# A change to a kernel

A Trainium2 kernel in raw Bass. Each change is traced through the code before it is run; then its result is given, and at the end why.

## The inputs

From the reference program:

~~~python
kernel_name = 'mk_macaron_d1_jaxref_r8_2dbc9f'
~~~

The reference program's inputs, by name, type and shape:

~~~text
L0_attn_q: float32 [2, 512, 512]
L0_attn_w_qkv: float32 [6144, 512]
L0_attn_w_dense: float32 [512, 4096]
L0_ffn_gate_w: float32 [16, 512]
L0_ffn_w_gate_up: float32 [16, 256, 512]
L0_ffn_w_down: float32 [16, 512, 128]
L0_ffn_shared_w_gate_up: float32 [1024, 512]
L0_ffn_shared_w_down: float32 [512, 512]
~~~

## The kernel

This version passes the check below. Parts that the changes do not touch are left out, as marked.

~~~python
from contextlib import ExitStack
from collections import namedtuple
import concourse.bass as bass
from concourse import mybir
F32 = mybir.dt.float32
F32R = mybir.dt.float32r
U32 = mybir.dt.uint32
I32 = mybir.dt.int32
ALU = mybir.AluOpType
ACT = mybir.ActivationFunctionType
AX_X = mybir.AxisListType.X
P = 128
BATCH, SEQ, HID = 2, 512, 512
TOK = BATCH * SEQ
TT = TOK // P
HC = HID // P
NEXP, INTER = 16, 128
NSH = 4
HALF = TT // BATCH
SLOTS = NSH * BATCH
BEFORE = 4
TILES = (2 * TOK + NEXP * (P - 1)) // P
WORDS = TILES // 4 + 1
EARLY_TILES = 7
LOADED_HALF = NEXP // 2 * 16
ROUNDED = 12582912.0
DOWN_ORDER = (0, 1, 2, 3, 4, 6, 5, 7)
DOWN_AT = {s: DOWN_ORDER.index(s) for s in DOWN_ORDER}
EARLY = (1, 8)
RING = 4
GU = HC * 2 * INTER
FRONT = 2 * INTER
FW = GU + HID
KV, G, D = 8, 4, 128
ST = SEQ // P
SCORE_SCALE = float(D) ** -0.5
MASKED = -1.0e30
EPS = 1e-5
TRI = [P * i * (i + 1) // 2 for i in range(ST + 1)]
COL = [0, 512, 896, 1152]
PARTS = ((0, 0), (0, 1), (1, 0))
PRODUCTS = ("a11", "s2", "s3", "a22", "a12", "s1", "s4")
WEIGHT = {"a11": "b11", "s2": "t2", "s3": "t3", "a22": "t4", "a12": "b21", "s1": "t1", "s4": "b22"}
BLOCK = {"a11": (0, 0), "s2": (0, 1), "s3": (1, 1), "a22": (1, 0), "a12": (0, 0), "s1": (1, 1), "s4": (0, 1)}
FRESH = ("a11", "a12", "s1")
NP = len(PRODUCTS)
LEFT = ("a11", "a12", "a22", "s2", "s1", "s3", "s4")
RIGHT = ("b11", "t2", "t3", "t1", "t4", "b21", "b22")
SUMS = ("s3", "s1", "s2", "s4")
DONE = (-8, -7, -5, -3, -1, 0, 2, 4)
LAST = ("a11", "a12", "s2", "s1", "s3", "s4", "a22")
AHEAD_TILES = (2, 3)
LAST_BANK = {"a11": 3, "s2": 3, "s3": 3, "a22": 3, "a12": 2, "s1": 5, "s4": 5}
def build(nc, x_in, ffn_w, gate_w, wq, wkv, wd, out):
    keep = ExitStack()
    with keep:
        def sb(name, shape, dt, stack=keep):
            return stack.enter_context(nc.sbuf_tensor(name, shape, dt))
        def pair(name, shape, stack=keep):
            return [sb(f"{name}_hi", shape, F32R, stack), sb(f"{name}_lo", shape, F32R, stack)]
        def sem(name):
            return keep.enter_context(nc.semaphore(name))
        def sems(prefix, names):
            return namedtuple("Sems", names)(*[sem(f"{prefix}_{n}") for n in names.split()])
        bank = [keep.enter_context(nc.psum_tensor(f"bank{i}", [P, 512], F32)) for i in range(8)]
# ... lines 66 to 145 left out
            def left_block(i, parities):
                block = pair(f"left0_{i}_{len(parities)}{parities[0]}", [P, 2 * P], st)
                for b in parities:
                    left0[b][i] = block
# ... lines 150 to 173 left out
        x_rows = nc.dram_tensor("x_rows", [TILES * P, HID], F32).ap()
        y_rows = nc.dram_tensor("y_rows", [TILES * P, HID], F32).ap()
        loaded = sems("loaded", "x0 x1 x2 x3 gate q kv d")
        consts = sems("consts", "mem ident below earlier counts fold ranks zero causal0 causal")
        NORMS = 3
# ... lines 179 to 183 left out
        once = sems("once", "gate_hi gate_lo cleared")
        ffn = [sems(f"ffn{n}", "gu_hi gu_lo dn_hi dn_lo g_mm u_mm silu mul act_hi act_lo d_mm added")
               for n in range(2)]
        moe = [sems(f"moe{n}", "weights x_mm x_out gu_mm silu mul h_mm h_out y_mm y_out added")
# ... lines 188 to 195 left out
        def wait(eng, s, value):
            if isinstance(value, int) and value <= 0:
                return
            eng.wait_ge(s, value)
# ... lines 200 to 202 left out
        def ab_of(s):
            return ab[0 if s == SLOTS - 1 else s % 2]
        def down_weights(e):
            return wdn_late if e == NSH - 1 else wdn
        def norm_bank(n, t):
            if n == 1:
                return t
            return 1 if (n, t) == (2, 1) else 4 + t % 4
        def copies(n, k, count):
            return 16 * (n * len(range(k, TILES, RING)) + count)
        def places(eng, it, loads=False):
            word = eng.value_load(tile_w[0:1, bass.ds(it, 1)], min_val=0, max_val=NEXP ** (RING + 2) - 1)
            at = [(word >> 4 * k & NEXP - 1) * FW for k in range(RING + 2)]
            if not loads:
                return at, None
            return at, [((word >> 4 * k + 3 & 1) + 1) * LOADED_HALF for k in range(RING + 2)]
        def tile_steps(step):
            for j in range(TILES + 1):
                step(j // RING, j % RING)
        def next_word(it, k):
            return k == RING - 1 and it < TILES // RING
        def exists(s, first, last):
            return first <= s <= last if isinstance(s, int) else True
        def att_slots(eng, slot):
            for k in range(8):
                slot(0, k)
            with eng.Fori(1, KV - 1) as g:
                for k in range(8):
                    slot(g, k)
            for k in range(8 + 1):
                slot(KV - 1, k)
        def att_tail(slot, first, last):
            for k in range(8 + first, 8 + last + 1):
                slot(KV - 1, k)
        UNITS = KV * BATCH * G
# ... lines 238 to 250 left out
        def quad_of(g, k):
            return 2 * g + (k - 5) // 4
        def left(i, head_pair, b):
            return left1[i] if head_pair else left0[b][i]
        def last_read(i, g, k, head_pair):
            quad = 2 * g + (k - 1) // 4
            b = (k - 1) // 4 % 2
            back = 1 if head_pair or left0[0][i] is left0[1][i] else 2
            return NP * (quad - back) + PRODUCTS.index(i) + 1
        def evacuated(g, k):
            quad, r = 2 * g + k // 4, k % 4
            if r == 0:
                return att.left_lo, 2 * NP * (quad - 1) + NP + 1
            if r == 1:
                return att.left_sum, 2 * len(SUMS) * quad
            if r == 2:
                return att.left_lo, 2 * NP * quad + 1
            return att.left_sum, 2 * len(SUMS) * quad + len(SUMS)
        PROJ_AHEAD = 4
        QPOS = (0, 1, 3, 5)
        def qpos(u, r, among=QPOS):
            return r if isinstance(u, int) and u >= UNITS - G else among[r]
        XPOS = (None, 2, 4, 6)
        def first_cuts(cut, first=0, last=2 + G):
            flat = "p c d -> p (c d)"
            for n, (w, raw) in enumerate([(wks, raw_kv[:, 0]), (wvs, raw_kv[:, 1])]
                                         + [(wqs[r], raw_q[:, r]) for r in range(G)]):
                if first <= n < last:
                    cut(w[0][:].rearrange(flat), w[1][:].rearrange(flat), raw.rearrange(flat), n + 1)
        def cuts(g, k, cut):
            flat = "p c d -> p (c d)"
            base = 6 + 6 * g
            if exists(8 * g + k, 0, UNITS - 9):
                if k == 3:
                    cut(wks[0][:].rearrange(flat), wks[1][:].rearrange(flat), raw_kv[:, 0].rearrange(flat), base + 1)
                    cut(wvs[0][:].rearrange(flat), wvs[1][:].rearrange(flat), raw_kv[:, 1].rearrange(flat), base + 2)
                if 4 <= k <= 7:
                    r = k - 4
                    cut(wqs[r][0][:].rearrange(flat), wqs[r][1][:].rearrange(flat), raw_q[:, r].rearrange(flat),
                        base + 3 + r)
        @block.sync
        def _(sp):
            xv = x_in.rearrange("(t p) h -> p t h", p=P)
            def load_x(pair_at):
                s = (loaded.x0, loaded.x1, loaded.x2, loaded.x3)[pair_at]
                part = slice(2 * pair_at, 2 * pair_at + 2)
                sp.dma_start(x[:, part, :], xv[:, part, :]).then_inc(s, 16)
            def load_shared(n, e):
                f = ffn[n]
                if e >= 2:
                    sp.wait_ge(f.dn_hi, e - 1)
                    sp.wait_ge(f.dn_lo, e - 1)
                sp.dma_start(raw_w[e % 2][:], ffn_w[NEXP + e]).then_inc(raw_loaded[e % 2], 16)
            def load_tile(n, it, k):
                j = 4 * it + k
                wait(sp, moe[n].x_mm, j - RING + 1)
                sp.dma_start(xn[:, k, :], x_rows[bass.ds(j * P, P), :]).then_inc(tile_in[k], 16)
            def store_tile(n, it, k):
                j = 4 * it + k
                sp.wait_ge(moe[n].y_out, j + 1)
                sp.dma_start(y_rows[bass.ds(j * P, P), :], xn[:, RING + k, :]).then_inc(tile_out[k], 16)
# ... lines 312 to 330 left out
                def load_expert(e):
                    sp.dma_start(experts[:, e * FW:(e + 1) * FW], ffn_w[e]).then_inc(moe[n].weights, 16)
# ... lines 333 to 387 left out
            for t in range(TT):
                sp.wait_ge(ffn[1].added, HALF * BEFORE + t + 1)
                sp.dma_start(out[t * P:(t + 1) * P, :], x[:, t, :]).then_inc(stored, 16)
            sp.wait_ge(stored, TT * 16)
        @block.gpsimd
        def _(pool):
# ... lines 394 to 401 left out
            nc.gpsimd.affine_select(out=ident[:], in_=ident[:], compare_op=ALU.not_equal, fill=1.0, base=0,
                                    pattern=[[-1, P]], channel_multiplier=1).then_inc(consts.ident, 1)
            nc.gpsimd.affine_select(out=below_f, in_=below_f, compare_op=ALU.is_gt, fill=0.0, base=0,
                                    pattern=[[1, P]], channel_multiplier=-1).then_inc(consts.below, 1)
            nc.gpsimd.affine_select(out=earlier[:], in_=earlier[:], compare_op=ALU.is_gt, fill=0.0, base=0,
                                    pattern=[[1, NEXP], [-1, NEXP]], channel_multiplier=0).then_inc(consts.earlier, 1)
            for m in range(2):
                wait(pool, consts.fold, m)
                nc.gpsimd.affine_select(out=fold[:], in_=fold[:], compare_op=ALU.not_equal, fill=1.0, base=-m * NEXP,
                                        pattern=[[-1, NEXP]], channel_multiplier=1).then_inc(consts.fold, 1)
            nc.gpsimd.tensor_copy(counts[:], counts_i[:]).then_inc(consts.counts, 1)
            def low_gu(n, e):
                pool.wait_ge(ffn[n].gu_hi, e + 1)
                nc.gpsimd.tensor_tensor(wgu[1][:].rearrange("p c k i -> p (c k i)"), raw_w[e % 2][:, 0:GU],
                                        wgu[0][:].bitcast(F32).rearrange("p c k i -> p (c k i)"),
                                        ALU.subtract).then_inc(ffn[n].gu_lo, 1)
            def low_dn(n, e):
                pool.wait_ge(ffn[n].dn_hi, e + 1)
                nc.gpsimd.tensor_tensor(wdn[1][:], raw_w[e % 2][:, GU:FW], wdn[0][:].bitcast(F32),
                                        ALU.subtract).then_inc(ffn[n].dn_lo, 1)
            def routed(n):
                base = n * TILES
                def back(par, at, count):
                    pool.wait_ge(tile_part.back_hi, base + count)
                    nc.gpsimd.tensor_tensor(tback[par][1][:], experts[:, bass.ds(at + FRONT, GU - FRONT)],
                                            tback[par][0][:].bitcast(F32),
                                            ALU.subtract).then_inc(tile_part.back_lo, 1)
                def step(it, k):
                    nonlocal at
                    j, par = 4 * it + k, k % 2
                    if j <= TILES - 2:
                        back(1 - par, at[k + 2], j + 2)
                    if next_word(it, k):
                        at, _ = places(pool, it + 1)
                pool.wait_ge(route[n].table, 1)
                at, _ = places(pool, 0)
                back(0, at[1], 1)
                low_dn(n, BEFORE // 2)
                tile_steps(step)
            def feed_forward(n):
                if n == 1:
                    low_gu(n, 0)
                pool.wait_ge(route[n].rows, 1)
                if n == 0:
                    pool.wait_ge(once.cleared, 16)
                for t in range(TT):
                    for m in range(2):
                        nc.gpsimd.indirect_dma_start(
                            out=x_rows, out_offset=bass.IndirectOffsetOnAxis(ap=rows[:, t, m:m + 1], axis=0),
                            in_=xn[:, t, :], in_offset=None).then_inc(route[n].scattered, 16)
                routed(n)
                for k in range(RING):
                    pool.wait_ge(tile_out[k], copies(n + 1, k, 0))
                pool.wait_ge(moe[n].y_mm, TILES)
                for t in range(TT):
                    for m in range(2):
                        nc.gpsimd.indirect_dma_start(
                            out=yg[:, t, m, :], out_offset=None, in_=y_rows,
                            in_offset=bass.IndirectOffsetOnAxis(ap=rows[:, t, m:m + 1], axis=0)
                        ).then_inc(gathered[t], 16)
                    if n == 0 and t == HALF + 1:
                        pool.wait_ge(moe[n].added, 2 * HALF)
                        first_cuts(low_part, 0, G)
            def slot(g, k):
                u = 8 * g + k
                r = k % 4
                if exists(u, 0, UNITS - 1):
                    for i in (3, 2, 0, 1):
                        if i == 3:
                            wait(pool, att.inv, u + 1)
                        s = sp_[k % 2][:, TRI[i]:TRI[i + 1]]
                        nc.gpsimd.tensor_tensor(s, s, pinv[k % 2][:, i:i + 1].to_broadcast([P, P * (i + 1)]),
                                                ALU.mult).then_inc(att.normed, 1)
                if 2 <= k <= 6:
                    rights(g, k)
                cuts(g, k, low_part)
            def rights(g, k):
                def low(i):
                    n = RIGHT.index(i)
                    pool.wait_ge(att.right_hi, NP * g + n + 1)
                    if i in ("t1", "t2", "t3", "t4"):
                        pool.wait_ge(att.right_sum, 4 * g + ("t1", "t3", "t2", "t4").index(i) + 1)
                    nc.gpsimd.tensor_tensor(right[i][1][:], raw_b[i], right[i][0][:].bitcast(F32),
                                            ALU.subtract).then_inc(att.right_lo, 1)
                def combined(i, a, b):
                    nc.gpsimd.tensor_tensor(raw_b[i], raw_b[a], raw_b[b], ALU.subtract).then_inc(att.right_sum, 1)
# ... lines 488 to 504 left out
            def low_part(hi, lo, raw, count):
                wait(pool, att.w_hi, count)
                nc.gpsimd.tensor_tensor(lo, raw, hi.bitcast(F32), ALU.subtract).then_inc(att.w_lo, 1)
            feed_forward(0)
            pool.wait_ge(ffn[0].act_lo, SLOTS)
            first_cuts(low_part, G)
            nc.gpsimd.memset(causal[:], 0.0).then_inc(consts.causal0, 1)
# ... lines 512 to 517 left out
        def _(act):
            def roots(n, h):
                act.wait_ge(norm[n].var, 2 * h + 1 if n == 2 else h + 1)
                part = slice(HALF * h, HALF * h + HALF)
                nc.scalar.activation(root[:, part], rvar[:, part], ACT.Sqrt).then_inc(norm[n].root, 1)
            def scaled(n, h):
                act.wait_ge(norm[n].var, 2 * h + 2)
                for t in range(HALF * h, HALF * h + HALF):
                    nc.scalar.activation(xn[:, t, :], x[:, t, :], ACT.Identity, bias=newt[:, t:t + 1],
                                         scale=rstd[:, t:t + 1]).then_inc(norm[n].mul, 1)
            def turned_norm(n, h):
                for t in range(HALF * h, HALF * h + HALF):
                    act.wait_ge(norm[n].transposed, t + 1)
                    nc.scalar.activation(xnT[0][:, :, t * P:(t + 1) * P],
                                         bank[norm_bank(n, t)][:].rearrange("p (c t) -> p c t", c=HC),
                                         ACT.Copy).then_inc(norm[n].hi, 1)
            def router(n):
                for b in range(BATCH):
                    act.wait_ge(route[n].logits, b + 1)
                    nc.scalar.activation(logT[b], bank[1 + 2 * b][0:2 * NEXP, :],
                                         ACT.Copy).then_inc(route[n].out, 1)
            def weigh(n):
                act.wait_ge(route[n].sub, 1)
                nc.scalar.activation(ratio[:], below_top[:], ACT.Exp).then_inc(route[n].exp, 1)
            def cut_gu(n, e):
                f = ffn[n]
                act.wait_ge(raw_loaded[e % 2], 16 * (n * NSH // 2 + e // 2 + 1))
                wait(act, f.u_mm, 2 * e)
                nc.scalar.activation(wgu[0][:].rearrange("p c k i -> p (c k i)"), raw_w[e % 2][:, 0:GU],
                                     ACT.Copy).then_inc(f.gu_hi, 1)
            def cut_dn(n, e):
                f = ffn[n]
                if e < NSH - 1:
                    wait(act, f.d_mm, 4 * 2 * e)
                nc.scalar.activation(down_weights(e)[0][:], raw_w[e % 2][:, GU:FW], ACT.Copy).then_inc(f.dn_hi, 1)
            def gate(n, s):
                f = ffn[n]
                act.wait_ge(f.g_mm, s + 1)
                wait(act, f.act_lo, s - 1)
                if s == 1:
                    act.wait_ge(route[n].turned, 1)
                nc.scalar.activation(sg[s % 2][:], bank[s % 2][:], ACT.Silu).then_inc(f.silu, 1)
            def high(n, s):
                f = ffn[n]
                act.wait_ge(f.mul, s + 1)
                wait(act, f.d_mm, 4 * (s - 1))
                nc.scalar.activation(ab_of(s)[0][:], sg[s % 2][:], ACT.Copy).then_inc(f.act_hi, 1)
            def shared(n, first, last):
                for s in range(first, last):
                    gate(n, s)
                    if s % 2 and s // 2 + 1 < NSH:
                        cut_gu(n, s // 2 + 1)
                    if s == SLOTS - 3:
                        cut_dn(n, NSH - 1)
                    high(n, s)
                    if s == 2:
                        cut_dn(n, 1)
            def routed(n):
                m = moe[n]
                base = n * TILES
                def turned(par, count):
                    act.wait_ge(m.x_mm, count)
                    nc.scalar.activation(xT[par][0][:].rearrange("p c t -> p (c t)"), bank[2 + par][:],
                                         ACT.Copy).then_inc(m.x_out, 1)
                def front(at):
                    nc.scalar.activation(tfront[0][:], experts[:, bass.ds(at, FRONT)],
                                         ACT.Copy).then_inc(tile_part.front_hi, 1)
                def back(par, at, there):
                    act.wait_ge(m.weights, there)
                    nc.scalar.activation(tback[par][0][:], experts[:, bass.ds(at + FRONT, GU - FRONT)],
                                         ACT.Copy).then_inc(tile_part.back_hi, 1)
                def step(it, k):
                    nonlocal at, there
                    j, par = 4 * it + k, k % 2
                    if j <= TILES - 2:
                        back(1 - par, at[k + 2], there[k + 2] if n == 0 and j < EARLY_TILES else 2 * LOADED_HALF)
                    if j <= TILES - 2:
                        turned(1 - par, j + 2)
                    if j >= 1:
                        act.wait_ge(m.h_mm, j)
                        nc.scalar.activation(hT[:], bank[4 + 1 - par][:, 0:P],
                                             ACT.Copy).then_inc(m.h_out, 1)
                    if j <= TILES - 2:
                        act.wait_ge(tile_part.front_mm, base + j + 1)
                        front(at[k + 2])
                    if next_word(it, k):
                        at, there = places(act, it + 1, loads=True)
                    if exists(j, 0, TILES - 1):
                        act.wait_ge(m.gu_mm, j + 1)
                        nc.scalar.activation(ht[:], bank[par][:, 0:INTER], ACT.Silu).then_inc(m.silu, 1)
                act.wait_ge(route[n].table, 1)
                at, there = places(act, 0, loads=True)
                back(0, at[1], there[1] if n == 0 else 2 * LOADED_HALF)
                act.wait_ge(ffn[n].dn_lo, BEFORE // 2)
                front(at[1])
                turned(0, 1)
                cut_dn(n, BEFORE // 2)
                tile_steps(step)
            def high_part(hi, lo, raw, count):
                nc.scalar.activation(hi, raw, ACT.Copy).then_inc(att.w_hi, 1)
            def attention():
                def high_parts(g, k):
                    u = 8 * g + k
                    if k == 3 and exists(u, 0, UNITS - 9):
                        act.wait_ge(loaded.kv, 16 * (g + 2))
                        act.wait_ge(att.proj_mm, PROJ_AHEAD + 7 * (2 * g) + XPOS[2] + 1)
                    if 4 <= k <= 7 and exists(u, 0, UNITS - 9):
                        act.wait_ge(loaded.q, 16 * (g + 2))
                        act.wait_ge(att.proj_mm, PROJ_AHEAD + 7 * (2 * g + (k - 1) // 4) + QPOS[(k - 1) % 4] + 1)
                    for i in {2: ("b11",), 3: ("t2", "t3"), 4: ("t1",), 5: ("t4", "b21"), 6: ("b22",)}.get(k, ()):
                        right_hi(g, i)
                    cuts(g, k, high_part)
                def right_hi(g, i):
                    if i == "b11":
                        act.wait_ge(loaded.d, 16 * (g + 1))
                    if i in ("t1", "t2", "t3", "t4"):
                        act.wait_ge(att.right_sum, 4 * g + ("t1", "t3", "t2", "t4").index(i) + 1)
                    used = {w: n for n, w in enumerate(WEIGHT[p] for p in PRODUCTS)}[i]
                    wait(act, att.o_mm, NP * (2 * g - 1) + used + 1)
                    nc.scalar.activation(right[i][0][:], raw_b[i], ACT.Copy).then_inc(att.right_hi, 1)
                def left_hi(g, k, i, src):
                    head_pair, b = ((k - 1) // 2) % 2, (k - 1) // 4 % 2
                    quad = 2 * g + (k - 1) // 4
                    if i in SUMS:
                        act.wait_ge(att.left_sum, len(SUMS) * (2 * quad + head_pair) + SUMS.index(i) + 1)
                    wait(act, att.o_mm, last_read(i, g, k, head_pair))
                    nc.scalar.activation(left(i, head_pair, b)[0][:], src, ACT.Copy).then_inc(att.left_hi, 1)
                def heads(g, k):
                    u = 8 * g + k
                    act.wait_ge(att.pv_mm, u)
                    if k % 2:
                        wait(act, att.left_lo, NP * (4 * g + k // 2))
                        nc.scalar.activation(first_o[:], bank[1][:], ACT.Copy)
                        left_hi(g, k, "a11", bank[1][:, 0:2 * P])
# ... lines 652 to 657 left out
                def turned_hi(u, n, lo_col, hi_col, b):
                    act.wait_ge(att.t_mm, 3 * u + n + 1)
                    if n == 0:
                        wait(act, att.pv_mm, u)
                    if n == 2:
                        nc.scalar.activation(pT_last[:], bank[b][:, hi_col - lo_col:hi_col - lo_col + P], ACT.Copy)
                    nc.scalar.activation(pT[0][:, lo_col:hi_col], bank[b][:, 0:hi_col - lo_col],
                                         ACT.Copy).then_inc(att.t_hi, 1)
                def query(src):
                    nc.scalar.activation(q_first[:], src[:, 0:P], ACT.Copy)
                    nc.scalar.activation(qT[0][:, P:], src[:, P:], ACT.Copy).then_inc(att.proj_hi, 1)
                def key(b):
                    nc.scalar.activation(k_first[b][:], bank[0][:, 0:P], ACT.Copy)
                    nc.scalar.activation(kT[b][0][:], bank[0][:], ACT.Copy).then_inc(att.proj_hi, 1)
                def value(b):
                    nc.scalar.activation(v_last[b][:], bank[0][:, 3 * P:], ACT.Copy)
                    nc.scalar.activation(vv[b][0][:, 0:3, :].rearrange("p c d -> p (c d)"), bank[0][:, 0:3 * P],
                                         ACT.Copy).then_inc(att.proj_hi, 1)
# ... lines 676 to 728 left out
            def feed_forward(n):
                if n == 0:
                    roots(2 * n, 0)
                if n == 1:
                    turned_norm(2 * n, 0)
                    act.wait_ge(att.o_mm, NP * (2 * KV - 1) + 1)
                cut_gu(n, 0)
                if n == 0:
                    turned_norm(2 * n, 0)
                if n == 0:
                    act.wait_ge(loaded.gate, 16)
                    nc.scalar.activation(gw[:, :, 0, :], gw_raw[:], ACT.Copy).then_inc(once.gate_hi, 1)
                roots(2 * n, 1)
                if n == 1:
                    scaled(2 * n, 1)
                cut_dn(n, 0)
                turned_norm(2 * n, 1)
                shared(n, 0, 1)
                router(n)
                shared(n, 1, 2)
                weigh(n)
                shared(n, 2, BEFORE)
                gate(n, BEFORE)
                routed(n)
                high(n, BEFORE)
                shared(n, BEFORE + 1, SLOTS - 2)
                if n == 0:
                    act.wait_ge(loaded.kv, 16)
                    first_cuts(high_part, 0, 2)
                shared(n, SLOTS - 2, SLOTS - 1)
                if n == 0:
                    act.wait_ge(loaded.q, 16)
                    first_cuts(high_part, 2)
                gate(n, SLOTS - 1)
                if n == 0:
                    roots(1, 0)
                high(n, SLOTS - 1)
# ... lines 766 to 772 left out
        def _(dve):
            def statistics(n, h, between=None):
# ... lines 775 to 778 left out
                def then(ins):
                    count[0] += 1
                    ins.then_inc(norm_chain, 1)
                    dve.wait_ge(norm_chain, count[0])
                if n == 1:
                    dve.wait_ge(ffn[0].added, HALF * (BEFORE + 1 + h))
                if n == 2:
                    dve.wait_ge(att.added, NP * (2 * KV - 1) + (LAST.index('s4') + 1 if h else 0))
# ... lines 787 to 803 left out
            def statistics_ahead():
                dve.wait_ge(att.added, NP * (2 * KV - 1) - 1)
                for t in AHEAD_TILES:
                    nc.vector.bn_stats(stats[:, t, :], x[:, t, :]).then_inc(norm_chain, 1)
# ... lines 808 to 822 left out
            def normalise(n, h):
                scaled(n, h, statistics(n, h))
            def turned_norm(n, h, first=0, last=HALF):
                s = norm[n]
                for t in range(HALF * h + first, HALF * h + last):
                    dve.wait_ge(s.hi, t + 1)
                    nc.vector.tensor_tensor(xnT[1][:, :, t * P:(t + 1) * P],
                                            bank[norm_bank(n, t)][:].rearrange("p (c t) -> p c t", c=HC),
                                            xnT[0][:, :, t * P:(t + 1) * P].bitcast(F32),
                                            ALU.subtract).then_inc(s.lo, 1)
# ... lines 833 to 835 left out
                def then(ins):
                    count[0] += 1
                    ins.then_inc(s.chain, 1)
                    dve.wait_ge(s.chain, count[0])
# ... lines 840 to 890 left out
            def low_gu(n, e):
                dve.wait_ge(ffn[n].gu_hi, e + 1)
                nc.vector.tensor_tensor(wgu[1][:].rearrange("p c k i -> p (c k i)"), raw_w[e % 2][:, 0:GU],
                                        wgu[0][:].bitcast(F32).rearrange("p c k i -> p (c k i)"),
                                        ALU.subtract).then_inc(ffn[n].gu_lo, 1)
            def low_dn(n, e):
                dve.wait_ge(ffn[n].dn_hi, e + 1)
                w = down_weights(e)
                nc.vector.tensor_tensor(w[1][:], raw_w[e % 2][:, GU:FW], w[0][:].bitcast(F32),
                                        ALU.subtract).then_inc(ffn[n].dn_lo, 1)
            def add_down(n, s, tiles=range(HALF)):
                f = ffn[n]
                for t in tiles:
                    tile = HALF * (s % 2) + t
                    dve.wait_ge(f.d_mm, HALF * DOWN_AT[s] + t + 1)
                    if s < BEFORE:
                        wait(dve, f.added, HALF * (s - 2) + t + 1)
                    else:
                        dve.wait_ge(moe[n].added, 8 * (s % 2) + 4 * (t // 2) + 3 + t % 2)
                    nc.vector.scalar_tensor_tensor(out=x[:, tile, :], in0=bank[4 + t][:], scalar=0.5,
                                                   in1=x[:, tile, :], op0=ALU.mult, op1=ALU.add).then_inc(f.added, 1)
            def multiply(n, s):
                f = ffn[n]
                dve.wait_ge(f.silu, s + 1)
                dve.wait_ge(f.u_mm, s + 1)
                nc.vector.tensor_tensor(sg[s % 2][:], sg[s % 2][:], bank[2 + s % 2][:], ALU.mult).then_inc(f.mul, 1)
            def low(n, s):
                f = ffn[n]
                dve.wait_ge(f.act_hi, s + 1)
                nc.vector.tensor_tensor(ab_of(s)[1][:], sg[s % 2][:], ab_of(s)[0][:].bitcast(F32),
                                        ALU.subtract).then_inc(f.act_lo, 1)
            def shared(n, first, last):
                for s in range(first, last):
                    if s == 1:
                        low_gu(n, 1)
                    multiply(n, s)
                    if s % 2 and s != 1 and s // 2 + 1 < NSH:
                        low_gu(n, s // 2 + 1)
                    low(n, s)
                    if s:
                        add_down(n, s - 1)
                    if s == 2:
                        low_dn(n, 1)
            def routed(n):
                m = moe[n]
                base = n * TILES
                def turned(par, count):
                    dve.wait_ge(m.x_out, count)
                    nc.vector.tensor_tensor(xT[par][1][:].rearrange("p c t -> p (c t)"), bank[2 + par][:],
                                            xT[par][0][:].bitcast(F32).rearrange("p c t -> p (c t)"),
                                            ALU.subtract).then_inc(tile_part.x_lo, 1)
                def front(at, count):
                    dve.wait_ge(tile_part.front_hi, base + count)
                    nc.vector.tensor_tensor(tfront[1][:], experts[:, bass.ds(at, FRONT)],
                                            tfront[0][:].bitcast(F32), ALU.subtract).then_inc(tile_part.front_lo, 1)
                def step(it, k):
                    nonlocal at
                    j, par = 4 * it + k, k % 2
                    if exists(j, 0, TILES - 2):
                        turned(1 - par, j + 2)
                        front(at[k + 2], j + 2)
                    if exists(j, 0, TILES - 1):
                        dve.wait_ge(m.silu, j + 1)
                        nc.vector.tensor_tensor(ht[:], ht[:], bank[par][:, INTER:2 * INTER],
                                                ALU.mult).then_inc(m.mul, 1)
                    if exists(j, 1, TILES):
                        dve.wait_ge(m.y_mm, j)
                        if exists(j, RING + 1, TILES):
                            dve.wait_ge(tile_out[(k - 1) % 4], copies(n, (k - 1) % 4, it + (k - 1) // 4))
                        nc.vector.tensor_copy(xn[:, RING + (k - 1) % 4, :], bank[6 + 1 - par][:]).then_inc(m.y_out, 1)
                    if next_word(it, k):
                        at, _ = places(dve, it + 1)
                dve.wait_ge(route[n].table, 1)
                at, _ = places(dve, 0)
                front(at[1], 1)
                turned(0, 1)
                add_down(n, BEFORE - 1)
                dve.wait_ge(route[n].scattered, 2 * TT * 16)
                tile_steps(step)
            def combine(n, t, parts=(0, 1)):
                for m in parts:
                    for tile in (t, t + 1):
                        if m == 0:
                            dve.wait_ge(gathered[tile], 2 * 16 * (n + 1))
                            dve.wait_ge(ffn[n].added, HALF * BEFORE)
                        wait(dve, moe[n].added, 2 * t + 2 * m - 1 + tile - t)
                        nc.vector.scalar_tensor_tensor(out=x[:, tile, :], in0=yg[:, tile, m, :],
                                                       scalar=wtop[:, tile, m:m + 1], in1=x[:, tile, :],
                                                       op0=ALU.mult, op1=ALU.add).then_inc(moe[n].added, 1)
            def attention():
                def turned_lo(u, n, lo_col, hi_col, b):
                    dve.wait_ge(att.t_hi, 3 * u + n + 1)
                    nc.vector.tensor_tensor(pT[1][:, lo_col:hi_col], bank[b][:, 0:hi_col - lo_col],
                                            pT[0][:, lo_col:hi_col].bitcast(F32), ALU.subtract).then_inc(att.t_lo, 1)
                def low(dst, src, hi, s):
                    nc.vector.tensor_tensor(dst, src, hi.bitcast(F32), ALU.subtract).then_inc(s, 1)
                def add_product(product, b):
                    i, before, o_bank = product
                    half, c = BLOCK[i]
                    part = x[:, 4 * b + 2 * half:4 * b + 2 * half + 2, c * (HID // 2):(c + 1) * (HID // 2)]
                    dve.wait_ge(att.o_mm, before + 1)
                    if isinstance(before, int) and before >= NP * (2 * KV - 1):
                        for p in [p for p in LAST[:LAST.index(i)] if BLOCK[p] == BLOCK[i]][-1:]:
                            dve.wait_ge(att.added, NP * (2 * KV - 1) + LAST.index(p) + 1)
                    nc.vector.tensor_tensor(part, o_bank[:].rearrange("p (t c) -> p t c", t=2), part,
                                            ALU.add).then_inc(att.added, 1)
                def left_lo(g, k, i, src):
                    head_pair, b = ((k - 1) // 2) % 2, (k - 1) // 4 % 2
                    quad = 2 * g + (k - 1) // 4
                    dve.wait_ge(att.left_hi, NP * (2 * quad + head_pair) + LEFT.index(i) + 1)
                    if i in SUMS:
                        dve.wait_ge(att.left_sum, len(SUMS) * (2 * quad + head_pair) + SUMS.index(i) + 1)
                    block = left(i, head_pair, b)
                    nc.vector.tensor_tensor(block[1][:], src, block[0][:].bitcast(F32),
                                            ALU.subtract).then_inc(att.left_lo, 1)
                def left_sum(dst, a, z, op):
                    nc.vector.tensor_tensor(dst, a, z, op).then_inc(att.left_sum, 1)
# ... lines 1008 to 1111 left out
                dve.wait_ge(att.proj_hi, 2)
                low(qT[1][:, P:], bank[1][:, P:], qT[0][:, P:], att.proj_out)
                scaled(1, 1, then)
                dve.wait_ge(att.proj_hi, 3)
                nc.vector.tensor_tensor(vv[0][1][:, 0:3, :].rearrange("p c d -> p (c d)"), bank[0][:, 0:3 * P],
                                        vv[0][0][:, 0:3, :].bitcast(F32).rearrange("p c d -> p (c d)"),
                                        ALU.subtract).then_inc(att.proj_out, 2)
                turned_norm(1, 1)
                att_slots(dve, slot)
                att_tail(slot, 1, 1)
                return norm_then
            def feed_forward(n, norm_then):
                if n == 0:
                    normalise(2 * n, 0)
                    turned_norm(2 * n, 0)
                    low_gu(n, 0)
                    normalise(2 * n, 1)
                else:
                    scaled(2 * n, 1, norm_then)
                if n == 0:
                    dve.wait_ge(once.gate_hi, 1)
                    nc.vector.tensor_tensor(gw[:, :, 1, :], gw_raw[:], gw[:, :, 0, :].bitcast(F32),
                                            ALU.subtract).then_inc(once.gate_lo, 1)
                turned_norm(2 * n, 1)
                low_dn(n, 0)
                shared(n, 0, 1)
                then = router(n)
                place(n, then)
                shared(n, 1, 2)
                tabulate(n, then)
                shared(n, 2, BEFORE)
                multiply(n, BEFORE)
                routed(n)
                low(n, BEFORE)
                multiply(n, BEFORE + 1)
                low_gu(n, NSH - 1)
                low(n, BEFORE + 1)
                low_dn(n, NSH - 1)
                combine(n, 0, (0,))
                multiply(n, SLOTS - 2)
                combine(n, 0, (1,))
                low(n, SLOTS - 2)
                combine(n, 2)
                add_down(n, SLOTS - 2)
            feed_forward(0, None)
            then = statistics(1, 0)
            multiply(0, SLOTS - 1)
            scaled(1, 0, then)
            low(0, SLOTS - 1)
            turned_norm(1, 0)
            combine(0, 4)
            combine(0, 6)
            add_down(0, SLOTS - 1)
            feed_forward(1, attention())
            multiply(1, SLOTS - 1)
            low(1, SLOTS - 1)
            combine(1, 4)
            add_down(1, SLOTS - 1, range(0, HALF // 2))
            combine(1, 6)
            add_down(1, SLOTS - 1, range(HALF // 2, HALF))
        @block.tensor
        def _(pe):
            def turn_norm(n, h):
                if n == 0:
                    pe.wait_ge(consts.ident, 1)
                for t in range(HALF * h, HALF * h + HALF):
                    pe.wait_ge(norm[n].mul, t + 1)
                    if n != 1:
                        wait(pe, norm[n].lo, t - 3)
                    for c in range(HC):
                        last = nc.tensor.transpose(bank[norm_bank(n, t)][:, c * P:(c + 1) * P], xn[:, t, c * P:(c + 1) * P],
                                                   ident[:])
                    last.then_inc(norm[n].transposed, 1)
            def router(n):
                if n == 0:
# ... lines 1187 to 1205 left out
            def first_gate_up(n):
                f = ffn[n]
                for m, (a, b) in enumerate(PARTS):
                    if m == 0:
# ... lines 1210 to 1226 left out
            def gate_up(n, s, halves=(0, 1)):
                f, tb, par = ffn[n], s % 2, s % 2
                pe.wait_ge(f.gu_lo, s // 2 + 1)
                pe.wait_ge(norm[2 * n].lo, HALF * (tb + 1))
# ... lines 1231 to 1244 left out
            def down(n, s, tiles=range(HALF)):
                f = ffn[n]
                w = down_weights(s // 2)
                first, second = s == BEFORE or s == BEFORE + 1, s > BEFORE + 1
                pe.wait_ge(f.dn_lo, s // 2 + 1)
                pe.wait_ge(f.act_lo, s + 1)
                for t in tiles:
# ... lines 1252 to 1255 left out
                    for m, (a, b) in enumerate(PARTS):
                        last = nc.tensor.matmul(bank[4 + t][:], ab_of(s)[a][:, t * P:(t + 1) * P],
                                                w[b][:], start=(m == 0 and not second), stop=(m == 2 and not first),
                                                skip_group_check=True)
                    last.then_inc(f.d_mm, 1)
            def rank(n):
                pe.wait_ge(route[n].chosen, 1)
                pe.wait_ge(consts.earlier, 1)
                pe.wait_ge(consts.ranks, 2)
                pe.wait_ge(ffn[n].mul, 1)
                flat = chosen[:].rearrange("p t e -> p (t e)")
                nc.tensor.matmul(bank[2][:, 0:TT * NEXP], below[:], flat, start=True, stop=False,
# ... lines 1268 to 1273 left out
            def turn(n, k, it, par, count):
                pe.wait_ge(tile_in[k], copies(n, k, it + 1))
                wait(pe, tile_part.x_lo, n * TILES + count - 2)
                for c in range(HC):
                    last = nc.tensor.transpose(bank[2 + par][:, c * P:(c + 1) * P], xn[:, k, c * P:(c + 1) * P],
                                               ident[:])
                last.then_inc(moe[n].x_mm, 1)
            def routed(n):
                m = moe[n]
                base = n * TILES
                def turn_hidden(j, par):
                    pe.wait_ge(m.mul, j)
                    if isinstance(j, int) and j <= 2:
                        pe.wait_ge(ffn[n].added, HALF * (BEFORE - 1) + j)
                    wait(pe, m.h_out, j - 1)
                    nc.tensor.transpose(bank[4 + 1 - par][:, 0:P], ht[:], ident[:]).then_inc(m.h_mm, 1)
                def step(it, k):
                    nonlocal at
                    j, par = 4 * it + k, k % 2
# ... lines 1293 to 1316 left out
                    if exists(j, 1, TILES):
                        pe.wait_ge(m.h_out, j)
                        if isinstance(j, int) and j <= 2:
                            pe.wait_ge(ffn[n].added, HALF * (BEFORE - 1) + 2 + j)
                        wait(pe, m.y_out, j - 2)
                        last = nc.tensor.matmul(bank[6 + 1 - par][:], hT[:], experts[:, bass.ds(at[k] + GU, HID)],
                                                start=True, stop=True)
                        last.then_inc(m.y_mm, 1)
                at, _ = places(pe, 0)
                tile_steps(step)
            def attention():
                def project(w, b, before, into=bank[0]):
                    wait(pe, att.proj_out, before)
                    m = 0
                    for c in range(HC):
                        for a, z in PARTS:
                            last = nc.tensor.matmul(into[:], w[a][:, c, :], xnT[z][:, c, b * SEQ:(b + 1) * SEQ],
                                                    start=(m == 0), stop=(m == 3 * HC - 1))
                            m += 1
                    last.then_inc(att.proj_mm, 1)
                def turn_value(before):
                    wait(pe, att.proj_out, before)
                    for j in range(ST):
                        last = nc.tensor.transpose(bank[0][:, j * P:(j + 1) * P], vT[:, j * P:(j + 1) * P], ident[:])
                    last.then_inc(att.proj_mm, 1)
                def turn(par, j, b, at):
                    for i in range(j, ST):
                        last = nc.tensor.transpose(bank[b][:, at + (i - j) * P:at + (i - j + 1) * P],
                                                   sp_[par][:, TRI[i] + j * P:TRI[i] + (j + 1) * P], ident[:])
                    return last
# ... lines 1347 to 1481 left out
            def keep_busy(count):
                for _ in range(count):
                    nc.tensor.transpose(bank[0][:, 0:P], ident[:], ident[:])
            def feed_forward(n):
                if n == 0:
                    pe.wait_ge(consts.ident, 1)
                    keep_busy(36)
                if n == 0:
                    turn_norm(2 * n, 0)
                    keep_busy(8)
                first_gate_up(n)
                turn_norm(2 * n, 1)
                router(n)
                gate_up(n, 1)
                down(n, 0)
                for s in range(2, BEFORE):
                    gate_up(n, s)
                    down(n, s - 1)
                gate_up(n, BEFORE)
                pe.wait_ge(route[n].table, 1)
                down(n, BEFORE - 1, range(0, HALF // 2))
                pe.wait_ge(ffn[n].mul, BEFORE + 1)
                turn(n, 0, 0, 0, 1)
                down(n, BEFORE - 1, range(HALF // 2, HALF))
                routed(n)
                gate_up(n, BEFORE + 1)
                pe.wait_ge(moe[n].y_out, TILES)
                down(n, BEFORE)
                gate_up(n, SLOTS - 2)
                gate_up(n, SLOTS - 1, (0,))
                down(n, SLOTS - 2)
                gate_up(n, SLOTS - 1, (1,))
                down(n, BEFORE + 1)
                if n == 0:
                    turn_norm(1, 0)
                down(n, SLOTS - 1)
# ... lines 1518 to 1520 left out
def _layout(np, q, w_qkv, w_dense, gate, w_gate_up, w_down, sh_gate_up, sh_down):
    gu = w_gate_up.reshape(NEXP, 2, INTER, HC, P).transpose(0, 4, 3, 1, 2).reshape(NEXP, P, GU)
    sgu = sh_gate_up.reshape(2, NSH, INTER, HC, P).transpose(1, 4, 3, 0, 2).reshape(NSH, P, GU)
    dn = w_down.transpose(0, 2, 1)
    sdn = sh_down.reshape(HID, NSH, INTER).transpose(1, 2, 0)
    ffn_w = np.concatenate([np.concatenate([gu, dn], 2), np.concatenate([sgu, sdn], 2)], 0)
    gate_w = gate.reshape(NEXP, HC, P).transpose(2, 1, 0)
    nq = KV * G * D
    wq = w_qkv[:nq].reshape(KV, G, D, HC, P).transpose(0, 4, 1, 3, 2)
    wkv = w_qkv[nq:].reshape(2, KV, D, HC, P).transpose(1, 4, 0, 3, 2)
    wd = w_dense.reshape(HID, KV, G, D).transpose(1, 3, 2, 0)
    return dict(x=q.reshape(TOK, HID), ffn_w=ffn_w, gate_w=gate_w, wq=wq, wkv=wkv, wd=wd)
def kernel(**inputs):
# ... lines 1534 to 1541 left out
    for name, v in laid.items():
        arrays[f"in_{name}"] = np.ascontiguousarray(v)
        args.append(nc.dram_tensor(f"in_{name}", v.shape, mybir.dt.from_np(v.dtype), kind="ExternalInput").ap())
    out = nc.dram_tensor("out_x", (TOK, HID), F32, kind="ExternalOutput").ap()
# ... lines 1546 to 1549 left out
~~~

## The check

Each version is built for the chip and then run in the instruction-level simulator with its race detector on. The run must end, and the outputs must be finite and agree with the reference within bounds. A version can fail by a data race, a semaphore race, a deadlock, NaN or inf, wrong values, a read of memory that it has not written, or a refusal by the build. The simulator fills memory that was never written with NaN and refuses most reads of bytes that still belong to an earlier tile. The race detector takes semaphore waits and drains, with what follows from them, as order. Queue order serves between TensorE's matmuls and transposes, except in the row-tile case below; on another engine it does not order a compute instruction's write after an earlier compute instruction's read, whatever the distance. It also counts as data races, when nothing orders them, two engines on one PSUM bank and 32-partition quadrant, reads included; two matmuls from different row tiles of one tiling mode into one bank and quadrant; and two Pool instructions in which different Q7 cores both read or both write the same 16 partitions, the cores being counted from each operand's start partition. A wait on an engine's compute instruction covers its earlier compute instructions. Most reads of SBUF or PSUM bytes last written under another tensor's name are refused, padding included.

## Change 1, to the kernel above

~~~diff
--- before.py
+++ after.py
@@ -23,6 +23,8 @@
 WORDS = TILES // 4 + 1
 EARLY_TILES = 7
 LOADED_HALF = NEXP // 2 * 16
+FIRST_BANKS = range(0, 2)
+LAST_BANKS = range(2, 4)
 ROUNDED = 12582912.0
 DOWN_ORDER = (0, 1, 2, 3, 4, 6, 5, 7)
 DOWN_AT = {s: DOWN_ORDER.index(s) for s in DOWN_ORDER}
@@ -436,8 +438,8 @@
                 pool.wait_ge(route[n].table, 1)
                 at, _ = places(pool, 0)
                 back(0, at[1], 1)
+                tile_steps(step)
                 low_dn(n, BEFORE // 2)
-                tile_steps(step)
             def feed_forward(n):
                 if n == 1:
                     low_gu(n, 0)
@@ -593,6 +595,8 @@
                         back(1 - par, at[k + 2], there[k + 2] if n == 0 and j < EARLY_TILES else 2 * LOADED_HALF)
                     if j <= TILES - 2:
                         turned(1 - par, j + 2)
+                    if j == TILES - 1:
+                        cut_dn(n, BEFORE // 2)
                     if j >= 1:
                         act.wait_ge(m.h_mm, j)
                         nc.scalar.activation(hT[:], bank[4 + 1 - par][:, 0:P],
@@ -611,7 +615,6 @@
                 act.wait_ge(ffn[n].dn_lo, BEFORE // 2)
                 front(at[1])
                 turned(0, 1)
-                cut_dn(n, BEFORE // 2)
                 tile_steps(step)
             def high_part(hi, lo, raw, count):
                 nc.scalar.activation(hi, raw, ACT.Copy).then_inc(att.w_hi, 1)
@@ -953,6 +956,8 @@
                         dve.wait_ge(m.silu, j + 1)
                         nc.vector.tensor_tensor(ht[:], ht[:], bank[par][:, INTER:2 * INTER],
                                                 ALU.mult).then_inc(m.mul, 1)
+                    if j == 0:
+                        add_down(n, BEFORE - 1, LAST_BANKS)
                     if exists(j, 1, TILES):
                         dve.wait_ge(m.y_mm, j)
                         if exists(j, RING + 1, TILES):
@@ -964,7 +969,7 @@
                 at, _ = places(dve, 0)
                 front(at[1], 1)
                 turned(0, 1)
-                add_down(n, BEFORE - 1)
+                add_down(n, BEFORE - 1, FIRST_BANKS)
                 dve.wait_ge(route[n].scattered, 2 * TT * 16)
                 tile_steps(step)
             def combine(n, t, parts=(0, 1)):
~~~

### Trace

1. The hunks in order.
 - Constants: `FIRST_BANKS = range(0, 2)`, `LAST_BANKS = range(2, 4)`.
 - Pool `routed`: `low_dn(n, 2)` moves behind `tile_steps(step)`; touches `wdn[1]`, `raw_w[0]`, `dn_lo`.
 - ACT `step`: `cut_dn(n, 2)` runs at j == TILES - 1; touches `wdn[0]`, `raw_w[0]`, `dn_hi`.
 - ACT prologue: the old `cut_dn` goes.
 - DVE `step`: `add_down(n, 3, LAST_BANKS)` at j == 0; banks 6 and 7, `x` tiles 6 and 7, `added`.
 - DVE prologue: `add_down` keeps only t = 0, 1 (banks 4 and 5).

2. Constants: TILES = (2048 + 2032) // 128 = 31, so j runs 0 to 31 and j == 30 is (it 7, k 2). The new ranges index t only. No memory grows.

3. Does the split `add_down` starve PE? `added` reaches 13 and 14 in the prologue and 15 and 16 at j = 0.
 - PE's `turn_hidden` waits for `HALF * (BEFORE - 1) + j`, which is 13 at j = 1 (bank 4) and 14 at j = 2 (bank 5).
 - The y matmul waits for 15 (bank 6) and 16 (bank 7).
 - At j = 0 DVE needs `x_out` 2, `front_hi` base + 2 and `silu` 1, from ACT's j = 0 step; `d_mm` 15 and 16 come from PE's `down` before `routed`. PE's j = 0 step is partly left out, but the printed waits on `added` start at j = 1.

 The banks match the counts, so no cycle appears and those two waits guard banks 6 and 7. The inner wait `HALF * (s - 2) + t + 1` is 7 and 8 for t = 2, 3, already reached.

4. Is ACT's later `cut_dn` safe as a write? It waits `d_mm` >= 16, and PE issues downs 0 to 3 (16 increments) before `routed`, so earlier readers of `wdn[0]` on PE are done. DVE's `low_dn(n, 1)` also read it; ACT's prologue wait `ffn[n].dn_lo, BEFORE // 2` stays and covers it. The read of `raw_w[0]` follows the `raw_loaded` wait in `cut_gu(n, 2)` at s = 3. At j = 30 it depends on nothing later. This write closes.

5. Does Pool's later `low_dn` hang? Pool's steps need `back_hi` up to base + 31, given by ACT at j = 29. Then `dn_hi` >= 3 comes from ACT at j = 30, which does not wait for Pool's `dn_lo`. Sync's loop is partly left out and a wait there cannot be excluded or assumed; no printed line makes a cycle.

6. Who increments `dn_lo`? DVE for e = 0, 1, 3 (`low_dn(n, 0)`, `low_dn(n, 1)`, `low_dn(n, NSH - 1)`), Pool for e = 2. PE's `down(n, 4)` waits `f.dn_lo, s // 2 + 1`, which is 3. Can the DVE increment for e = 3 arrive before Pool's for e = 2?
 - DVE after `routed`: `low(n, 4)`, `multiply(n, 5)`, `low_gu(n, 3)`, `low(n, 5)`, `low_dn(n, 3)`. Their waits are `act_hi` 5, `silu` and `u_mm` 6, `gu_hi` 4, `act_hi` 6, `dn_hi` 4.
 - ACT gives those from `high(n, 4)`, `gate(n, 5)`, `cut_gu(n, 3)`, `cut_dn(n, 3)` and `high(n, 5)`. `cut_dn` for e = 3 skips the `d_mm` wait, because `down_weights(3)` is `wdn_late`. `high(n, 5)` waits only `d_mm` 16, reached before `routed`.
 - PE runs `gate_up(n, 5)` before `down(n, 4)`, so `g_mm` and `u_mm` 6 do not need `dn_lo` 3.
 - The load of `raw_w[1]` for e = 3 waits `dn_lo` >= 2 only.

 No printed link runs from Pool's `low_dn(n, 2)` to DVE's `low_dn(n, 3)`. Pool's gathers follow it, but DVE's `combine(n, 0, (0,))`, which waits for `gathered`, stands after `low_dn(n, 3)`.

7. Was there a link before? Pool's `low_dn` stood before the `back` instructions of the steps; a wait on a later `back_lo` covers earlier Pool compute instructions, and the gate-up products use `tback`. The consuming wait is in left-out lines of `routed`. With the move, `low_dn` follows the last `back`, so that chain no longer covers it.

8. Consequence: `dn_lo` stands at 2, and two unordered increments, Pool's and DVE's, can each make it 3. If DVE's lands first, PE's `down(n, 4)` reads `wdn[1]` while Pool may still write it. The Trainium skill's overview says engines run in parallel and synchronise only through semaphores, so Pool's likely lead in time is no order. `dn_hi` has ACT as its only printed incrementer and stays sound.

9. Weighing: the bank split and the `wdn[0]` write close. The fault is the wait for `dn_lo` 3 that either increment can meet; the data race on `wdn[1]` follows from it only if DVE leads. The forecast is a semaphore race on `ffn[0].dn_lo`; left-out `gate_up` lines are the remaining doubt.

Verdict before the run: it fails with a semaphore race (chance of passing: 12 in 100).

### Result

The version failed with a semaphore race.

~~~text
SemaphoreRace: DVE (I-6069) increments semaphore 167:ffn0_dn_lo from 3 to 4 and is not ordered after PE (I-10153)'s wait for it >= 3, which can be met by Pool (I-1022) (incremented it to 3) and also by this update: on hardware the wait may pass after either.
~~~

## Trying a fix

Steps 6 to 8 found it: Pool's `low_dn(n, 2)` is I-1022, PE's wait for 3 in `down(n, 4)` is I-10153, and DVE's `low_dn(n, 3)` is I-6069, taking 3 to 4. The DVE increment needs order after Pool's; its own helper can wait for count `e`.

~~~diff
--- before.py
+++ after.py
@@ -899,4 +899,5 @@
             def low_dn(n, e):
                 dve.wait_ge(ffn[n].dn_hi, e + 1)
+                wait(dve, ffn[n].dn_lo, e)
                 w = down_weights(e)
                 nc.vector.tensor_tensor(w[1][:], raw_w[e % 2][:, GU:FW], w[0][:].bitcast(F32),
~~~

For e = 3 DVE now increments only after Pool's increment to 3, so PE's wait cannot pass without Pool; both values of n are covered. The e = 0 wait is skipped and e = 1 counts DVE's own increment. Pool's `low_dn(n, 2)` needs ACT's j = 30 step and no later DVE work, so no cycle appears. A left-out reuse of `raw_w[0]` that relied on Pool's earlier position is the remaining risk. Chance of passing: 87 in 100.

The patched version passed the check.

The run confirms that one wait in DVE's `low_dn` closes the race with both moves and the bank split kept; it was not run on a chip. It cures the fault, though the wait at e = 1 adds nothing. Given up is DVE's e = 3 subtraction running ahead of Pool's e = 2; a wait before `low_dn(n, NSH - 1)` would also do. The try says that the DVE increment needs order after Pool's; order after PE's wait for 3 would also have made it safe. `down(n, 5)` also waits for 3, but it follows `down(n, 6)`, which has already waited for 4, so the try names the right wait.

## Why change 1 failed

The check's message reports an increment that could meet PE's wait in place of the one it counted. Such an increment must be ordered after the wait or after the increments that the wait counted, and DVE's was ordered after neither. Before the change, Pool's `low_dn` preceded the `back` instructions of the steps, so a wait on a later `back_lo` would cover it; that wait is likely in left-out lines.

A chip could be harmed if DVE led: PE could read `wdn[1]` unfinished, since the Trainium skill's architecture page says engines synchronise only through semaphores.

The trace in hindsight. The forecast was right. Step 6 decided it, by listing both engines that increment `dn_lo` and finding no printed link from Pool to DVE; step 8 gave the starting value.

Two of step 6's uses of "only" are too strong. `high(n, 5)` also waits for `mul` 6, which DVE's `multiply(n, 5)` gives before `low_dn(n, 3)`, and the load for e = 3 also waits for `dn_hi` 2. Its second point also has ACT give `u_mm` 6, which its third point rightly takes from PE's `gate_up(n, 5)`. None of these adds the missing link.

Step 7 rested on left-out lines for the old protection. Step 5 left Sync's loop open; the patched version, which keeps both moves, ran to its end, so that doubt closes for it. The trace did not list the `f.d_mm` wait for 16 that left ACT's prologue with `cut_dn`. The patched version does not put it back and passed, so the check did not need it there.

To carry over. When one engine's increment of a semaphore shared by two engines is moved later, check that every increment of the other engine that could meet a wait counting the moved one is still ordered behind the moved one or behind that wait. Look also for a later instruction whose wait used to give that order.
